# A change to a kernel

A Trainium2 kernel in Tile for eight cores. Each change is traced through the code before it is run; then its result is given, and at the end why.

## The inputs

From the reference program:

~~~python
kernel_name = 'mk_xattn_ffn_d1_seqx_r4_9a0e3e'
~~~

The reference program's inputs, by name, type and shape, before any split over the cores:

~~~text
x: bfloat16 [1, 2048, 256]
ctx_512: bfloat16 [1, 1601, 128]
L0_xattn_Wq: bfloat16 [256, 256]
L0_xattn_Wkv: bfloat16 [512, 128]
L0_xattn_Wo: bfloat16 [256, 256]
L0_ffn_kernel_router_DE: bfloat16 [256, 8]
L0_ffn_kernel_gating_EDF: bfloat16 [8, 256, 512]
L0_ffn_kernel_up_EDF: bfloat16 [8, 256, 512]
L0_ffn_kernel_down_EFD: bfloat16 [8, 512, 256]
~~~

## The kernel

This version passes the check below.

~~~python
import contextlib
import numpy as np
import concourse.bass as bass
from concourse import mybir
from concourse.masks import make_identity
from concourse.kernels.custom_comms.mesh import tile_mesh_allgather_device
F32 = mybir.dt.float32
BF = mybir.dt.bfloat16
ACT = mybir.ActivationFunctionType
ALU = mybir.AluOpType
T = 256
QB = 64
NB = T // QB
S = 1601
NJ = 12
E = 8
FF = 512
def input_shard_spec():
    return {"x": (None, ("core_a", "core_b", "hbm"), None)}
def _consts():
    c = np.zeros((128, 436), np.float32)
    p = np.arange(128)
    c[:, 0] = (p // 16) % 2 == 0
    c[:, 1] = (p // 16) % 2 == 1
    for h in range(8):
        c[:, 2 + h] = p // 16 == h
        c[:, 18 + 8 + h] = p // 16 == h
    for h in range(16):
        c[h, 34 + h % 2] = 1.0
        a = 164 + (h // 2) * 34 + (h % 2) * 17
        c[h, a:a + 17] = 1.0
    c[:, 36:164] = np.eye(128)
    return c
class _Buf:
    def __init__(self, pool):
        self.pool, self.users, self.left, self.t = pool, [], 0, None
class _Op:
    def __init__(self, eng, dur, fn, deps, p, acq, use, t):
        self.eng, self.dur, self.fn, self.p, self.acq, self.use, self.t = eng, dur, fn, p, acq, use, t
        self.deps = [d for d in deps if d is not None]
        self.outs, self.n, self.ready, self.end = [], len(self.deps), t, None
class _Sched:
    LAT = {("PE", "PE"): 0, ("DVE", "DVE"): 127, ("ACT", "ACT"): 30}
    def __init__(self, caps):
        self.caps, self.ops = dict(caps), []
    def op(self, eng, dur, fn, *deps, p=0.0, acq=None, use=(), t=0):
        o = _Op(eng, dur, fn, deps, p, acq, list(use), t)
        for d in o.deps:
            d.outs.append(o)
        for bf in o.use + ([acq] if acq else []):
            bf.users.append(o)
            bf.left += 1
        self.ops.append(o)
        return o
    def run(self):
        free = dict.fromkeys(("PE", "ACT", "DVE", "POOL"), 0)
        wait = {e: [o for o in self.ops if o.eng == e and o.n == 0] for e in free}
        now, running, order, todo = 0, [], [], len(self.ops)
        while todo or running:
            for e in free:
                if free[e] > now:
                    continue
                best = None
                for o in wait[e]:
                    if o.ready <= now and (o.acq is None or self.caps[o.acq.pool] > 0):
                        if best is None or o.p < best.p:
                            best = o
                if best is None:
                    continue
                wait[e].remove(best)
                if best.acq is not None:
                    self.caps[best.acq.pool] -= 1
                d = best.dur * (1.6 if e == "PE" and now < 7000 else 1)
                best.end = free[e] = now + d
                running.append(best)
                order.append(best)
                todo -= 1
            nxt = [o.end for o in running] + [o.ready for e in free for o in wait[e] if o.ready > now]
            assert nxt, "no operation can start"
            now = min(nxt)
            for o in [o for o in running if o.end <= now]:
                running.remove(o)
                for bf in o.use + ([o.acq] if o.acq else []):
                    bf.left -= 1
                    if bf.left == 0:
                        self.caps[bf.pool] += 1
                for c in o.outs:
                    c.n -= 1
                    c.ready = max(c.ready, o.end + self.LAT.get((o.eng, c.eng), 100))
                    if c.n == 0:
                        wait[c.eng].append(c)
        return order
def kernel(tc, ins, outs):
    nc = tc.nc
    x_d = ins["x"][0]
    z_d = ins["ctx_512"][0]
    wq_d, wkv_d, wo_d = ins["L0_xattn_Wq"], ins["L0_xattn_Wkv"], ins["L0_xattn_Wo"]
    wr_d = ins["L0_ffn_kernel_router_DE"]
    wg_d, wu_d, wd_d = (ins["L0_ffn_kernel_gating_EDF"], ins["L0_ffn_kernel_up_EDF"],
                        ins["L0_ffn_kernel_down_EFD"])
    out_d = outs[0][0]
    const_d = nc.inline_tensor(_consts(), name="kconsts")
    with contextlib.ExitStack() as st:
        cp = st.enter_context(tc.sbuf_pool(name="cp", bufs=1))
        wk = st.enter_context(tc.sbuf_pool(name="wk", bufs=2))
        ptp = st.enter_context(tc.sbuf_pool(name="ptp", bufs=12))
        ps_s = st.enter_context(tc.psum_pool(name="ps_s", bufs=2))
        ps_o = st.enter_context(tc.psum_pool(name="ps_o", bufs=1))
        ps_g = st.enter_context(tc.psum_pool(name="ps_g", bufs=2))
        ps_d = st.enter_context(tc.psum_pool(name="ps_d", bufs=1))
        ET = mybir.EngineType
        ordered = st.enter_context(contextlib.ExitStack())
        ordered.enter_context(tc.manual_schedule(engines={ET.PE, ET.Activation, ET.DVE}))
        sch = _Sched({"s": 2, "g": 2, "o": 1, "d": 1, "pt": 11})
        cur = [sch]
        def op(*a, **k):
            return cur[0].op(*a, **k)
        cst = cp.tile([128, 436], F32, name="cst")
        x_sb = cp.tile([128, 2, 256], BF, name="x_sb")
        z_sb = cp.tile([128, 13, 128], BF, name="z_sb")
        z64 = cp.tile([128, 128], BF, name="z64")
        wkv_sb = cp.tile([128, 4, 128], BF, name="wkv_sb")
        wq_sb = cp.tile([128, 2, 256], BF, name="wq_sb")
        wo_sb = cp.tile([128, 2, 256], BF, name="wo_sb")
        xr = x_d.rearrange("(t p) d -> p t d", p=128)
        wkvr = wkv_d.rearrange("(o p) l -> p o l", p=128)
        nc.sync.dma_start(out=x_sb[:, 0], in_=xr[:, 0])
        nc.scalar.dma_start(out=wkv_sb[:, 0], in_=wkvr[:, 0])
        nc.sync.dma_start(out=z_sb[:, 0:4, :], in_=z_d[0:512, :].rearrange("(p j) l -> p j l", p=128))
        nc.scalar.dma_start(out=wq_sb[:], in_=wq_d.rearrange("(o p) i -> p o i", p=128))
        nc.sync.dma_start(out=cst[:, 0:36], in_=const_d[:, 0:36])
        nc.sync.dma_start(out=z_sb[:, 4:12, :], in_=z_d[512:1536, :].rearrange("(p j) l -> p j l", p=128))
        nc.sync.dma_start(out=wkv_sb[:, 1:4], in_=wkvr[:, 1:4])
        nc.sync.dma_start(out=x_sb[:, 1], in_=xr[:, 1])
        nc.sync.dma_start(out=z64[0:64, :], in_=z_d[1536:1600, :])
        nc.sync.dma_start(out=z64[64:128, :], in_=z_d[1536:1600, :])
        nc.sync.dma_start(out=z_sb[0:1, 12, :], in_=z_d[1600:1601, :])
        nc.sync.dma_start(out=cst[:, 36:436], in_=const_d[:, 36:436])
        nc.sync.dma_start(out=wo_sb[:], in_=wo_d.rearrange("(o p) i -> p o i", p=128))
        x_res = cp.tile([64, NB, 256], BF, name="x_res")
        nc.sync.dma_start(out=x_res[:], in_=x_d.rearrange("(b p) d -> p b d", p=64))
        wr_b = cp.tile([128, 2, 8], BF, name="wr_b")
        nc.sync.dma_start(out=wr_b[:], in_=wr_d.rearrange("(k p) e -> p k e", p=128))
        wg = cp.tile([128, E, 2, FF], BF, name="wg")
        wu = cp.tile([128, E, 2, FF], BF, name="wu")
        wd = cp.tile([128, E, 4, 256], BF, name="wd")
        for e in range(E):
            nc.sync.dma_start(out=wg[:, e], in_=wg_d[e].rearrange("(k p) f -> p k f", p=128))
            nc.sync.dma_start(out=wu[:, e], in_=wu_d[e].rearrange("(k p) f -> p k f", p=128))
            nc.sync.dma_start(out=wd[:, e], in_=wd_d[e].rearrange("(f p) d -> p f d", p=128))
        vcopy = nc.vector.tensor_copy
        acopy = nc.scalar.copy
        def gbuf(shape, dt, name):
            return ps_g.tile(shape, dt, name=name, tag="g")
        def pe_evac(name, shape, dt, mm, evs, *deps, dur, p, t=0, pool="g", pe_p=None):
            bf = _Buf(pool)
            def go():
                bf.t = gbuf(shape, dt, name)
                mm(bf.t)
            m = op("PE", dur, go, *deps, p=p if pe_p is None else pe_p, acq=bf, t=t)
            return [op(e, d, (lambda f=f: f(bf.t)), m, p=pp, use=[bf]) for e, d, f, pp in evs]
        zz = cp.tile([128, 512], BF, name="zz")
        identb = cp.tile([128, 128], BF, name="identb")
        ident = cst[:, 36:164]
        nhalf = cp.tile([128, 2], F32, name="nhalf")
        onesb = cp.tile([128, 128], BF, name="onesb")
        tb = cp.tile([1, 1], F32, name="tb")
        V = cp.tile([128, NJ, 16, 17], BF, name="V")
        VL = cp.tile([128, 4, 2, 34], BF, name="VL")
        v1r = cp.tile([1, 16, 17], BF, name="v1r")
        Qp = [cp.tile([128, 2, T], BF, name=f"Qp{u}") for u in range(2)]
        Qz = [cp.tile([128, 4, 2, T], BF, name=f"Qz{u}") for u in range(2)]
        wr = cp.tile([128, 2, 8], F32, name="wr")
        o_zz = op("DVE", 280, lambda: nc.vector.memset(zz[:], 0.0), p=-9)
        op("ACT", 1400, lambda: nc.scalar.activation(tb[:], zz[0:1, 0:1], ACT.Exp), o_zz, p=-9, t=1400)
        o_id = op("POOL", 1700, lambda: make_identity(nc, identb[:]), p=-9)
        o_c = op("POOL", 170, lambda: (nc.gpsimd.memset(nhalf[:], -0.5), nc.gpsimd.memset(onesb[:], 1.0)), p=-8)
        o_qz0 = op("DVE", 1080, lambda: nc.vector.memset(Qz[0][:], 0.0), p=-8)
        def warm(n):
            dum = ps_d.tile([128, 512], F32, name="dum", tag="d")
            for _ in range(n):
                nc.tensor.matmul(dum[:], zz[:, 0:128], zz[:])
        op("PE", 1320, lambda: warm(5), o_zz, p=-9)
        xn = cp.tile([128, 2, 256], BF, name="xn")
        def ln1(t, arr, p):
            st1 = cp.tile([128, 6], F32, name=f"st1{t}")
            mv1 = cp.tile([128, 2], F32, name=f"mv1{t}")
            ve1 = cp.tile([128, 1], F32, name=f"ve1{t}")
            rs1 = cp.tile([128, 1], F32, name=f"rs1{t}")
            def f():
                nc.vector.bn_stats(st1[:], x_sb[:, t, :])
                nc.vector.bn_aggr(mv1[:], st1[:])
                nc.vector.tensor_scalar(ve1[:], mv1[:, 1:2], 1e-5, None, ALU.add)
            a = op("DVE", 740, f, p=p, t=arr)
            b = op("POOL", 505, lambda: nc.gpsimd.tensor_tensor(rs1[:], ve1[:], nhalf[:, 0:1], ALU.pow), a, o_c, p=-5)
            return op("DVE", 256, lambda: nc.vector.tensor_scalar(
                xn[:, t, :], x_sb[:, t, :], mv1[:, 0:1], rs1[:], ALU.subtract, ALU.mult), b, p=p)
        wkvT = cp.tile([128, 512], BF, name="wkvT")
        wqT = cp.tile([128, 2, 256], BF, name="wqT")
        zT = cp.tile([128, 13 * 128], BF, name="zT")
        zT1 = cp.tile([128, 1], BF, name="zT1")
        KT = [cp.tile([128, 13 * 128], BF, name=f"KT{u}") for u in range(2)]
        K1 = [cp.tile([128, 1], F32, name=f"K1{u}") for u in range(2)]
        xnT = cp.tile([128, 2, 256], BF, name="xnT")
        def tr4(src, n):
            def mm(ps):
                for i in range(n):
                    nc.tensor.transpose(ps[:, i * 128:(i + 1) * 128], src(i), identb[:])
            return mm
        def ztrans(c, eng, p, t):
            cp_ = acopy if eng == "ACT" else vcopy
            return pe_evac("pz", [128, 512], BF, tr4(lambda i: z_sb[:, 4 * c + i, :], 4),
                           [(eng, 478 if eng == "ACT" else 331, lambda ps: cp_(zT[:, c * 512:(c + 1) * 512], ps[:]), p)],
                           o_id, dur=264, p=p, t=t)[0]
        def kproj(u, c, eng, p, *deps):
            cp_ = acopy if eng == "ACT" else vcopy
            def mm(ps):
                nc.tensor.matmul(ps[:], wkvT[:, u * 128:(u + 1) * 128], zT[:, c * 512:(c + 1) * 512])
            return pe_evac("pk", [128, 512], F32, mm,
                           [(eng, 478 if eng == "ACT" else 598, lambda ps: cp_(KT[u][:, c * 512:(c + 1) * 512], ps[:]), p)],
                           *deps, dur=263, p=p)[0]
        def vproj(j0, p, *deps):
            def mm(ps):
                for i in range(2):
                    nc.tensor.matmul(ps[:, i, :], zT[:, (j0 + i) * 128:(j0 + i + 1) * 128], wkvT[:, 256:512])
            return pe_evac("pv", [128, 2, 256], F32, mm,
                           [("DVE", 598, lambda ps: vcopy(V[:, j0:j0 + 2, :, 0:16],
                                                          ps[:].rearrange("p i (h d) -> p i h d", d=16)), p)],
                           *deps, dur=263, p=p)[0]
        def xtrans(t, p, *deps):
            def mm(ps):
                for k in range(2):
                    nc.tensor.transpose(ps[:, k, :], xn[:, t, k * 128:(k + 1) * 128], identb[:])
            return pe_evac("px", [128, 2, 128], BF, mm,
                           [("DVE", 198, lambda ps: vcopy(xnT[:, :, t * 128:(t + 1) * 128], ps[:]), p)],
                           *deps, dur=132, p=p)[0]
        o_qz1 = op("POOL", 1735, lambda: nc.gpsimd.memset(Qz[1][:], 0.0), p=3)
        def qproj(u, t, p, *deps):
            ts = slice(t * 128, (t + 1) * 128)
            def mm(ps):
                for k in range(2):
                    nc.tensor.matmul(ps[:], wqT[:, k, u * 128:(u + 1) * 128], xnT[:, k, ts],
                                     start=(k == 0), stop=(k == 1))
            def ev(ps):
                for par in range(2):
                    nc.vector.tensor_scalar(Qp[u][:, par, ts], ps[:], cst[:, par:par + 1], None, ALU.mult)
            q = pe_evac("pqq", [128, 128], F32, mm, [("DVE", 516, ev, p)], *deps, dur=132, p=p)[0]
            def z():
                for g in range(4):
                    rs = slice(32 * g, 32 * g + 32)
                    nc.gpsimd.tensor_copy(Qz[u][rs, g, :, ts], Qp[u][rs, :, ts])
            return q, op("POOL", 1344, z, q, o_qz1 if u else o_qz0, p=t)
        J = -7.0
        o_xn0 = ln1(0, 2200, J)
        o_wk0 = pe_evac("pw", [128, 128], BF, tr4(lambda i: wkv_sb[:, 0, :], 1),
                        [("ACT", 158, lambda ps: acopy(wkvT[:, 0:128], ps[:]), J)], o_id, dur=66, p=J, t=2720)[0]
        o_z = [ztrans(0, "ACT", J, 3200)]
        o_xt0 = xtrans(0, J, o_xn0)
        def wq_mm(ps):
            for k in range(2):
                for o in range(2):
                    nc.tensor.transpose(ps[:, k, o * 128:(o + 1) * 128], wq_sb[:, o, k * 128:(k + 1) * 128], identb[:])
        o_wq = pe_evac("pq", [128, 2, 256], BF, wq_mm, [("DVE", 331, lambda ps: vcopy(wqT[:], ps[:]), J)],
                       o_id, dur=264, p=J, t=3650)[0]
        o_k = {(0, 0): kproj(0, 0, "ACT", J, o_wk0, o_z[0])}
        o_q = {(0, 0): qproj(0, 0, J, o_wq, o_xt0)}
        o_z.append(ztrans(1, "ACT", J + 1, 4700))
        jp = iter(range(1, 100))
        def nj():
            return 1 + next(jp) * 0.01
        o_k[0, 1] = kproj(0, 1, "DVE", J + 1, o_wk0, o_z[1])
        o_wkr = pe_evac("pwr", [128, 384], BF, tr4(lambda i: wkv_sb[:, i + 1, :], 3),
                        [("DVE", 265, lambda ps: vcopy(wkvT[:, 128:512], ps[:]), nj())], o_id, dur=198, p=nj(), t=5150)[0]
        o_z.append(ztrans(2, "DVE", nj(), 4700))
        o_k[0, 2] = kproj(0, 2, "DVE", nj(), o_wk0, o_z[2])
        o_q[1, 0] = qproj(1, 0, nj(), o_wq, o_xt0)
        o_k[1, 0] = kproj(1, 0, "DVE", nj(), o_wkr, o_z[0])
        o_v = {}
        o_v[0] = vproj(0, nj(), o_wkr, o_z[0])
        o_v[2] = vproj(2, nj(), o_wkr, o_z[0])
        o_k[1, 1] = kproj(1, 1, "DVE", nj(), o_wkr, o_z[1])
        o_v[4] = vproj(4, nj(), o_wkr, o_z[1])
        o_v[6] = vproj(6, nj(), o_wkr, o_z[1])
        o_k[1, 2] = kproj(1, 2, "DVE", nj(), o_wkr, o_z[2])
        o_v[8] = vproj(8, nj(), o_wkr, o_z[2])
        o_v[10] = vproj(10, nj(), o_wkr, o_z[2])
        o_vm = op("POOL", 848, lambda: nc.gpsimd.memset(V[:, :, :, 16:17], 1.0), p=1)
        def vlm():
            nc.gpsimd.memset(VL[:], 0.0)
            nc.gpsimd.memset(VL[0:64, :, 0, :].rearrange("p g (a c) -> p g a c", a=2)[:, :, :, 16:17], 1.0)
            nc.gpsimd.memset(VL[64:128, :, 1, :].rearrange("p g (a c) -> p g a c", a=2)[:, :, :, 16:17], 1.0)
            nc.gpsimd.memset(v1r[:], 1.0)
        o_vl = op("POOL", 600, vlm, p=2)
        o_wr = op("POOL", 136, lambda: nc.gpsimd.tensor_copy(wr[:], wr_b[:]), p=4, t=8200)
        woT = cp.tile([128, 2, 256], BF, name="woT")
        o_wo = []
        for o in range(2):
            wops = [cp.tile([128, 8, 16], BF, name=f"wop{o}{par}") for par in range(2)]
            def wcp(o=o, wops=wops):
                for par in range(2):
                    nc.gpsimd.tensor_copy(
                        wops[par][:], wo_sb[:, o, :].rearrange("p (r a d) -> p r a d", a=2, d=16)[:, :, par, :])
            c = op("POOL", 460, wcp, p=5, t=7700)
            def womm(ps, wops=wops):
                for par in range(2):
                    nc.tensor.transpose(ps[:, par, :], wops[par][:].rearrange("p r d -> p (r d)"), identb[:])
            o_wo.append(pe_evac("pw2", [128, 2, 128], BF, womm,
                                [("DVE", 198, lambda ps, o=o: vcopy(woT[:, :, o * 128:(o + 1) * 128], ps[:]), 3)],
                                c, o_id, dur=132, p=3)[0])
        V1 = cp.tile([16, 272], BF, name="V1")
        P1 = cp.tile([16, NB, 2, QB], BF, name="P1")
        kbs = [cp.tile([128, 16], BF, name=f"kb{u}") for u in range(2)]
        def lt_mm(ps):
            nc.tensor.transpose(ps[:, 0:128], z64[:], identb[:])
            nc.tensor.transpose(ps[:, 128:129], z_sb[0:1, 12, :], identb[0:1, 0:1])
        def lt_ev(ps):
            vcopy(zT[:, 1536:1664], ps[:, 0:128])
            vcopy(zT1[:], ps[:, 128:129])
        o_lt = pe_evac("pz3", [128, 256], BF, lt_mm, [("DVE", 200, lt_ev, nj())], o_id, dur=176, p=nj(), t=6300)[0]
        o_lk = []
        for u in range(2):
            def lk_mm(ps, u=u):
                nc.tensor.matmul(ps[:, 0:64], wkvT[:, u * 128:(u + 1) * 128], zT[:, 1536:1600])
                nc.tensor.matmul(ps[:, 64:65], wkvT[:, u * 128:(u + 1) * 128], zT1[:])
            def lk_ev(ps, u=u):
                vcopy(KT[u][:, 1536:1600], ps[:, 0:64])
                vcopy(K1[u][:], ps[:, 64:65])
                nc.vector.tensor_scalar(kbs[u][:], cst[:, 2 + 16 * u:18 + 16 * u], K1[u][:], None, ALU.mult)
            o_lk.append(pe_evac("pk3", [128, 65], F32, lk_mm, [("DVE", 470, lk_ev, nj())], o_lt, o_wkr, dur=70, p=nj())[0])
        def lv_mm(ps):
            nc.tensor.matmul(ps[:], zT[:, 1536:1664], wkvT[:, 256:512])
        def lv_ev(ps):
            for u in range(2):
                sl = slice(64 * u, 64 * u + 64)
                for a in range(2):
                    vcopy(VL[sl, :, u, 17 * a:17 * a + 16],
                          ps[sl, 128 * u:128 * u + 128].rearrange("p (g a d) -> p g a d", a=2, d=16)[:, :, a, :])
        o_lv = pe_evac("pv3", [128, 256], F32, lv_mm, [("DVE", 520, lv_ev, nj())], o_lt, o_wkr, o_vl, dur=131, p=nj())[0]
        o_v1r = pe_evac("pv1", [1, 256], F32, lambda ps: nc.tensor.matmul(ps[:], zT1[:], wkvT[:, 256:512]),
                        [("DVE", 390, lambda ps: vcopy(v1r[:, :, 0:16], ps[:].rearrange("p (h d) -> p h d", d=16)), nj())],
                        o_lt, o_wkr, o_vl, dur=180, p=nj())[0]
        o_v1 = pe_evac("pv1b", [16, 272], F32,
                       lambda ps: nc.tensor.matmul(ps[:], onesb[0:1, 0:16], v1r[:].rearrange("p h d -> p (h d)")),
                       [("DVE", 400, lambda ps: nc.vector.tensor_tensor(V1[:], ps[:], cst[0:16, 164:436], ALU.mult), 3)],
                       o_v1r, o_c, dur=200, p=3)[0]
        o_xt1 = xtrans(1, 3, ln1(1, 5600, 3))
        for u in range(2):
            o_q[u, 1] = qproj(u, 1, 3, o_wq, o_xt1)
        p1 = cp.tile([16, T], F32, name="p1")
        def k1_mm(ps):
            n = 0
            for u in range(2):
                for par in range(2):
                    nc.tensor.matmul(ps[:], kbs[u][:], Qp[u][:, par, :], start=(n == 0), stop=(n == 3))
                    n += 1
        o_p1e = pe_evac("ps1", [16, 256], F32, k1_mm,
                        [("ACT", 264, lambda ps: nc.scalar.activation(p1[:], ps[:], ACT.Exp, scale=0.25), 0)],
                        *o_lk, *[o_q[u, t][0] for u in range(2) for t in range(2)], dur=540, p=3)[0]
        def p1_ev():
            for par in range(2):
                nc.vector.tensor_scalar(P1[:, :, par, :], p1[:].rearrange("p (b q) -> p b q", b=NB),
                                        cst[0:16, 34 + par:35 + par], None, ALU.mult)
        o_p1 = op("DVE", 400, p1_ev, o_p1e, p=3)
        slots = [(b, s) for b in range(NB) for s in range(25)]
        banks = [(k, g) for k in range(25) for g in (0, 2, 1, 3)]
        tiles = [banks[i:i + 2] for i in range(0, 100, 2)]
        N_T = len(tiles)
        def scores(tl, mode, ps):
            for i in range(4):
                for bi, (k, g) in enumerate(tl):
                    b, s = slots[4 * k + i]
                    rows = {32: slice(32 * g, 32 * g + 32), 64: slice(64 * (g // 2), 64 * (g // 2) + 64),
                            128: slice(0, 128)}[mode]
                    r0 = rows.start
                    cols = slice(b * QB, (b + 1) * QB)
                    for u, keys, po in ([(s // 12, slice(s % 12 * 128, s % 12 * 128 + 128), 0)] if s < 24 else
                                        [(0, slice(1536, 1600), 0), (1, slice(1536, 1600), 64)]):
                        rhs = Qp[u][rows, :, cols] if mode == 32 else Qz[u][rows, g, :, cols]
                        nk = keys.stop - keys.start
                        nc.tensor.matmul(ps[po:po + nk, bi, i], KT[u][rows, keys], rhs, tile_position=(r0, po))
        o_exp, b_pt = [], []
        for ti, tl in enumerate(tiles):
            mode = 32 if ti < 4 else (128 if 13 <= ti < 22 else 64)
            bs, bp = _Buf("s"), _Buf("pt")
            deps, left = set(), 0
            for k, g in tl:
                for i in range(4):
                    b, s = slots[4 * k + i]
                    for u in ([s // 12] if s < 24 else [0, 1]):
                        q = o_q[u, b // 2]
                        deps |= {q[0] if mode == 32 else q[1], o_k[u, s % 12 // 4] if s < 24 else o_lk[u]}
                    left += s == 24
            def go(tl=tl, mode=mode, bs=bs):
                bs.t = ps_s.tile([128, 2, 4, 2, 64], F32, name="ps", tag="s")
                scores(tl, mode, bs.t)
            so = op("PE", (528 if mode == 128 else 373) + 55 * left, go, *deps, p=0 + ti * 0.001, acq=bs)
            def ex(bs=bs, bp=bp):
                bp.t = ptp.tile([128, 2, 4, 128], BF, name="ptile")
                nc.scalar.activation(bp.t[:].rearrange("p a b c -> p (a b c)"),
                                     bs.t[:].rearrange("p a b c d -> p (a b c d)"), ACT.Exp, scale=0.25)
            o_exp.append(op("ACT", 904, ex, so, p=2 + ti * 0.001, acq=bp, use=[bs]))
            b_pt.append(bp)
        o_bufs = [_Buf("o") for _ in range(NB)]
        o_av = {b: [] for b in range(NB)}
        for ti, tl in enumerate(tiles):
            per = {}
            for bi, (k, g) in enumerate(tl):
                for i in range(4):
                    b, s = slots[4 * k + i]
                    per.setdefault(b, []).append((s, g, bi, i))
            for b, items in per.items():
                deps = {o_exp[ti], o_vm}
                for s, g, bi, i in items:
                    deps.add(o_lv if s == 24 else o_v[s % 12 // 2 * 2])
                first = not o_av[b]
                def go(b=b, items=items, ti=ti, first=first):
                    if first:
                        o_bufs[b].t = ps_o.tile([128, 8, 34], F32, name="o_ps", tag="o")
                    o = o_bufs[b].t
                    for s, g, bi, i in items:
                        pslot = b_pt[ti].t[:, bi, i, :]
                        if s < 24:
                            u, j = divmod(s, 12)
                            pr = 4 * u + g
                            nc.tensor.matmul(o[:, pr, :], pslot,
                                             V[:, j, 2 * pr:2 * pr + 2, :].rearrange("p a c -> p (a c)"),
                                             start=first, stop=False, skip_group_check=True)
                            first = False
                        else:
                            nc.tensor.matmul(o[:].rearrange("p (u g) c -> p u g c", u=2)[:, :, g, :], pslot,
                                             VL[:, g, :, :], start=False, stop=False, skip_group_check=True)
                o_av[b].append(op("PE", 26 * len(items), go, *deps, *o_av[b][:1], p=20 + ti * 0.01,
                                  acq=o_bufs[b] if first else None,
                                  use=[b_pt[ti]] + ([] if first else [o_bufs[b]])))
        every = [cp.tile([64, 8, 258 if b == NB - 1 else 256], BF, name=f"every{b}") for b in range(NB)]
        rall = cp.tile([128, NB, 8], F32, name="rall")
        rcl = cp.tile([128, NB * 8], F32, name="rcl")
        rok = cp.tile([128, NB * 8], BF, name="rok")
        nok = cp.tile([64, 1], F32, name="nok")
        C = -3.0
        def chain(b, o_in=None):
            last = b == NB - 1
            t_ = {}
            def wt(name, shape, dt, bufs=2):
                if name not in t_:
                    t_[name] = wk.tile(shape, dt, name=name, bufs=bufs)
                return t_[name]
            def fin_o():
                nc.tensor.matmul(o_bufs[b].t[:].rearrange("p r c -> p (r c)"), P1[:, b].rearrange("p a q -> p (a q)"),
                                 V1[:], start=False, stop=True, skip_group_check=True)
            x = o_in or op("PE", 140, fin_o, *o_av[b], o_p1, o_v1, p=C, use=[o_bufs[b]])
            def norm():
                r, on, o = rall[:, b], wt("on", [128, 8, 16], F32), o_bufs[b].t
                for a in range(2):
                    sl = slice(64 * a, 64 * a + 64)
                    nc.vector.reciprocal(r[sl, :], o[sl, :, 17 * a + 16])
                for a in range(2):
                    sl = slice(64 * a, 64 * a + 64)
                    nc.vector.tensor_tensor(on[sl, :, :], o[sl, :, 17 * a:17 * a + 16],
                                            r[sl, :].unsqueeze(2).to_broadcast([64, 8, 16]), ALU.mult)
            x = op("DVE", 680, norm, x, p=C, use=[o_bufs[b]])
            fl = None
            if last and o_in is None:
                rf = rall[:].rearrange("p b r -> p (b r)")
                def safe():
                    nc.vector.tensor_scalar(rcl[:], rf, 1e19, 1e20, ALU.max, ALU.min)
                    nc.vector.tensor_tensor(rok[:], rcl[:], rf, ALU.is_equal)
                fl = op("DVE", 330, safe, x, p=4)
                fl = pe_evac("pfl", [64, NB * 8], F32, lambda ps: nc.tensor.matmul(ps[:], onesb[:, 0:64], rok[:]),
                             [("DVE", 130, lambda ps: nc.vector.tensor_reduce(
                                 nok[:], ps[:], mybir.AxisListType.X, ALU.add), 1)], fl, dur=90, p=1)[0]
            def pt_mm(ps):
                nc.tensor.transpose(ps[:], t_["on"][:].rearrange("p r d -> p (r d)"), ident)
            def pt_ev(ps):
                oT = wt("oT", [128, 2, 128], BF)
                vcopy(oT[:, 0, :], ps[:])
                nc.vector.tensor_tensor(oT[:, 1, :], ps[:], oT[:, 0, :], ALU.subtract)
            x = pe_evac("pt", [128, 128], F32, pt_mm, [("DVE", 527, pt_ev, C)], x, dur=131, p=C)[0]
            def wo_mm(ps):
                n = 0
                for hl in range(2):
                    for a in range(2):
                        nc.tensor.matmul(ps[:], t_["oT"][:, hl, 64 * a:64 * a + 64], woT[:, a, :],
                                         start=(n == 0), stop=(n == 3))
                        n += 1
            def wo_ev(ps):
                x1 = wt("x1", [64, 256], F32, 4)
                st2, mv2, ve2 = wt("st2", [64, 6], F32), wt("mv2", [64, 2], F32), wt("ve2", [64, 1], F32)
                nc.vector.tensor_tensor(x1[:], ps[:], x_res[:, b, :], ALU.add)
                nc.vector.bn_stats(st2[:], x1[:])
                nc.vector.bn_aggr(mv2[:], st2[:])
                nc.vector.tensor_scalar(ve2[:], mv2[:, 1:2], 1e-5, None, ALU.add)
            x = pe_evac("pw3", [64, 256], F32, wo_mm, [("DVE", 1200, wo_ev, C)], x, *o_wo, dur=530, p=C)[0]
            x = op("POOL", 505, lambda: nc.gpsimd.tensor_tensor(
                wt("rs2", [64, 1], F32)[:], t_["ve2"][:], nhalf[0:64, 0:1], ALU.pow), x, o_c, p=C)
            x = op("DVE", 323, lambda: nc.vector.tensor_scalar(
                wt("xn2", [64, 256], F32)[:], t_["x1"][:], t_["mv2"][:, 0:1], t_["rs2"][:], ALU.subtract, ALU.mult), x, p=C)
            def px_mm(ps):
                for k in range(2):
                    nc.tensor.transpose(ps[:, k, :], t_["xn2"][:, k * 128:(k + 1) * 128], cst[0:64, 36:100])
            x, xb = pe_evac("px2", [128, 2, 64], F32, px_mm,
                            [("DVE", 198, lambda ps: vcopy(wt("xT", [128, 2, 64], F32)[:], ps[:]), C - 0.1),
                             ("DVE", 198, lambda ps: vcopy(wt("xTb", [128, 2, 64], BF, 4)[:], ps[:]), C)],
                            x, dur=132, p=C)
            def pr_mm(ps):
                for k in range(2):
                    nc.tensor.matmul(ps[:], t_["xT"][:, k, :], wr[:, k, :], start=(k == 0), stop=(k == 1))
            def r1(ps):
                nc.vector.max(wt("m8", [64, 8], F32)[:], ps[:])
                nc.vector.tensor_scalar(wt("nm", [64, 1], F32)[:], t_["m8"][:, 0:1], -0.5, None, ALU.mult)
                vcopy(wt("lg", [64, 8], F32)[:], ps[:])
            x = pe_evac("pr", [64, 8], F32, pr_mm, [("DVE", 345, r1, C)], x, o_wr, dur=250, p=C)[0]
            x = op("ACT", 130, lambda: nc.scalar.activation(
                wt("te", [64, 8], F32)[:], t_["lg"][:], ACT.Tanh, scale=0.5, bias=t_["nm"][:]), x, p=-1)
            def r2():
                td, pe, sm, p8 = (wt("td", [64, 8], F32), wt("pe", [64, 8], F32), wt("sm", [64, 1], F32),
                                  wt("p8", [64, 8], F32))
                nc.vector.tensor_scalar(td[:], t_["te"][:], -1.0, 1.0, ALU.mult, ALU.add)
                nc.vector.reciprocal(td[:], td[:])
                nc.vector.scalar_tensor_tensor(pe[:], t_["te"][:], 1.0, td[:], ALU.add, ALU.mult, accum_out=sm[:])
                nc.vector.max(p8[:], pe[:])
                nc.vector.reciprocal(sm[:], sm[:])
                nc.vector.scalar_tensor_tensor(wt("dp", [64, 1], F32)[:], p8[:, 0:1], p8[:, 1:2], sm[:],
                                               ALU.subtract, ALU.mult)
            x = op("DVE", 1180, r2, x, p=C)
            x = op("ACT", 94, lambda: nc.scalar.activation(
                wt("t2", [64, 2], F32)[:, 0:1], t_["dp"][:], ACT.Tanh, scale=0.5), x, p=-1)
            def r3():
                f = 1.0 if last else 0.5
                t2, wa, wb, w = t_["t2"], wt("wa", [64, 8], F32), wt("wb", [64, 8], F32), wt("w", [64, 8], BF)
                nc.vector.tensor_scalar(t2[:, 1:2], t2[:, 0:1], -0.5 * f, 0.5 * f, ALU.mult, ALU.add)
                nc.vector.tensor_scalar(wa[:], t_["lg"][:], t_["m8"][:, 0:1], t2[:, 0:1], ALU.is_ge, ALU.mult)
                nc.vector.tensor_scalar(wb[:], t_["lg"][:], t_["m8"][:, 1:2], t2[:, 1:2], ALU.is_ge, ALU.mult)
                nc.vector.scalar_tensor_tensor(w[:], wa[:], f, wb[:], ALU.mult, ALU.add)
            x = op("DVE", 850, r3, x, p=C)
            x = op("DVE" if last else "POOL", 602 if last else 995, lambda: (nc.vector if last else nc.gpsimd).tensor_tensor(
                wt("wdg", [64, 8, 64], BF)[:], identb[0:64, 0:64].unsqueeze(1).to_broadcast([64, 8, 64]),
                t_["w"][:].unsqueeze(2).to_broadcast([64, 8, 64]), ALU.mult), x, p=C)
            def xw_ev(k):
                def f(ps):
                    nc.vector.tensor_tensor(wt("xw", [128, 2, 8, 64], BF, 4)[:, k], ps[:],
                                            t_["xTb"][:, k, :].unsqueeze(1).to_broadcast([128, 8, 64]), ALU.mult)
                return f
            xws = pe_evac("pwb", [128, 8, 64], F32, lambda ps: nc.tensor.matmul(
                ps[:].rearrange("p e t -> p (e t)"), onesb[0:64, :], t_["wdg"][:].rearrange("p e t -> p (e t)")),
                [("DVE", 602, xw_ev(0), C), ("DVE", 602, xw_ev(1), C)], x, xb, dur=263, p=C)
            bd = _Buf("d")
            F = 30 + 5 * b
            prev, sh, o_down = [], {}, []
            for e in range(E):
                if last and e % 8 in (0, 1, 2, 3, 6, 7):
                    new = e % 2 == 0
                    bg = sh.setdefault(e // 2, _Buf("s"))
                else:
                    new, bg = True, _Buf("g")
                h = {}
                def pg(bg=bg, e=e):
                    return bg.t[:, e % 2].rearrange("p (a f) c q -> p a (f c) q", a=2) if bg.pool == "s" else bg.t
                def gate(e=e, bg=bg, new=new, pg=pg):
                    if new:
                        bg.t = (ps_s.tile([128, 2, 4, 2, 64], F32, name="pg3", tag="s") if bg.pool == "s" else
                                gbuf([128, 2, 4, 64], F32, "pg"))
                    for f in range(4):
                        for k in range(2):
                            nc.tensor.matmul(pg()[:, 0, f, :], wg[:, e, k, f * 128:(f + 1) * 128], t_["xTb"][:, k, :],
                                             start=(k == 0), stop=(k == 1))
                def up(e=e, pg=pg):
                    for f in range(4):
                        for k in range(2):
                            nc.tensor.matmul(pg()[:, 1, f, :], wu[:, e, k, f * 128:(f + 1) * 128],
                                             t_["xw"][:, k, e, :], start=(k == 0), stop=(k == 1))
                def act(h=h, pg=pg):
                    h["th"] = wk.tile([128, 4, 64], F32, name="th", bufs=6)
                    if last:
                        nc.scalar.activation(h["th"][:], pg()[:, 0], ACT.Silu)
                    else:
                        nc.scalar.activation(h["th"][:], pg()[:, 0], ACT.Tanh, scale=0.5)
                def prod(h=h, pg=pg):
                    a = h["th"]
                    if not last:
                        a = wk.tile([128, 4, 64], F32, name="a")
                        nc.vector.scalar_tensor_tensor(a[:], h["th"][:], 1.0, pg()[:, 0], ALU.add, ALU.mult)
                    h["h"] = wk.tile([128, 4, 64], BF, name="h", bufs=8)
                    nc.vector.tensor_tensor(h["h"][:], a[:], pg()[:, 1], ALU.mult)
                def down(e=e, h=h):
                    if e == 0:
                        bd.t = ps_d.tile([128, 2, 64], F32, name="pd", tag="d")
                    for dd in range(2):
                        for f in range(4):
                            nc.tensor.matmul(bd.t[:, dd, :], wd[:, e, f, dd * 128:(dd + 1) * 128], h["h"][:, f, :],
                                             start=(e == 0 and f == 0 and dd == 0), stop=(e == E - 1 and f == 3),
                                             skip_group_check=True)
                gdeps = [xb] + ([] if last else xws) + ([o_exp[-1]] if last else []) + ([] if new else [prev[-1]])
                og = op("PE", 264, gate, *gdeps, p=F + 2 + e * 0.01, acq=bg if new else None, use=[] if new else [bg])
                prev.append(og)
                ou = op("PE", 264, up, og, *xws, p=F + 1 + e * 0.01, use=[bg])
                oa = op("ACT", 264, act, og, ou if not last else None, p=1 if not last else 3, use=[bg])
                oh = op("DVE", 335 if last else 800, prod, oa, ou, p=5, use=[bg])
                o_down.append(op("PE", 264, down, oh, *o_down[:1], p=F + e * 0.01,
                                 acq=bd if e == 0 else None, use=[] if e == 0 else [bd]))
            x = op("DVE", 198, lambda: vcopy(wt("ds", [128, 2, 64], F32)[:], bd.t[:]), *o_down, p=C + 0.5, use=[bd])
            def pf_mm(ps):
                for dd in range(2):
                    nc.tensor.transpose(ps[:, dd * 128:(dd + 1) * 128], t_["ds"][:, dd, :], ident)
            def pf_ev(ps):
                n = 258 if last else 256
                Y = wt(f"Y{n}", [64, n], BF)
                if last:
                    nc.vector.tensor_scalar(Y[:, 256:258], nok[:].to_broadcast([64, 2]), -1.0, 128.0 * NB * 8,
                                            ALU.mult, ALU.add)
                nc.vector.tensor_tensor(Y[:, 0:256], ps[:], t_["x1"][:], ALU.add)
                tile_mesh_allgather_device(tc, every[b][:], Y[:], "R p f -> S p R f", replica_groups=[list(range(8))])
                nc.sync.dma_start(out=out_d.rearrange("(r b p) d -> b p r d", r=8, p=64)[b], in_=every[b][:, :, 0:256])
            pe_evac("pf", [64, 256], F32, pf_mm, [("DVE", 335, pf_ev, C + 0.5)], x, fl, dur=264, p=C + 0.5)
        for b in range(NB):
            chain(b)
        for o in sch.run():
            o.fn()
        ordered.close()
        bad = cp.tile([1, 1], F32, name="bad")
        badi = cp.tile([1, 1], mybir.dt.int32, name="badi")
        nc.vector.tensor_reduce(bad[:], every[NB - 1][0:1, :, 256], mybir.AxisListType.X, ALU.max)
        nc.vector.tensor_scalar(badi[:], bad[:], 1.0, None, ALU.min)
        flag = nc.values_load(badi[0:1, 0:1], min_val=0, max_val=1)
        VS = cp.tile([65, 16, 17], BF, name="VS")
        with tc.If(flag > 0):
            for u in range(2):
                vcopy(KT[u][:, 1600:1601], K1[u][:])
            vcopy(zT[:, 1600:1601], zT1[:])
            pv = gbuf([65, 256], F32, "pvs")
            nc.tensor.matmul(pv[:], zT[:, 1536:1601], wkvT[:, 256:512])
            vcopy(VS[:, :, 0:16], pv[:].rearrange("p (h d) -> p h d", d=16))
            nc.vector.memset(VS[:, :, 16:17], 1.0)
            for b in range(NB):
                cols = slice(b * QB, (b + 1) * QB)
                o = ps_o.tile([128, 8, 34], F32, name="o_ps", tag="o")
                for pr in range(8):
                    u, g = divmod(pr, 4)
                    qs = wk.tile([128, 128], BF, name="qs")
                    vcopy(qs[:].rearrange("p (a q) -> p a q", a=2), Qz[u][:, g, :, cols])
                    m2 = wk.tile([128, 2], F32, name="m2")
                    for c in range(2):
                        n = 1024 if c == 0 else 577
                        ps = ps_s.tile([128, 1024], F32, name="pm", tag="s")
                        for k0 in range(0, n, 512):
                            k1 = min(k0 + 512, n)
                            nc.tensor.matmul(ps[:, k0:k1], qs[:], KT[u][:, c * 1024 + k0:c * 1024 + k1])
                        nc.vector.reduce_max(m2[:, c:c + 1], ps[:, 0:n], mybir.AxisListType.X)
                    m = wk.tile([128, 1], F32, name="m")
                    mh = wk.tile([128, 1], BF, name="mh")
                    ml = wk.tile([128, 1], F32, name="ml")
                    mhf = wk.tile([128, 1], F32, name="mhf")
                    nc.vector.tensor_tensor(m[:], m2[:, 0:1], m2[:, 1:2], ALU.max)
                    vcopy(mh[:], m[:])
                    vcopy(mhf[:], mh[:])
                    nc.vector.tensor_tensor(ml[:], m[:], mhf[:], ALU.subtract)
                    dg = wk.tile([128, 2, 128], BF, name="dg")
                    nc.vector.tensor_scalar(dg[:, 0], ident, mhf[:], -1.0, ALU.mult, ALU.mult)
                    nc.vector.tensor_scalar(dg[:, 1], ident, ml[:], -1.0, ALU.mult, ALU.mult)
                    for js in (range(0, 8), range(8, 13)):
                        ps = ps_s.tile([128, 8, 128], F32, name="pse", tag="s")
                        pt = ptp.tile([128, 8, 128], BF, name="ptile")
                        for i, j in enumerate(js):
                            nk = 128 if j < NJ else 65
                            nc.tensor.matmul(ps[0:nk, i], KT[u][:, j * 128:j * 128 + nk], qs[:], start=True, stop=False)
                            for d in range(2):
                                nc.tensor.matmul(ps[0:nk, i], onesb[:, 0:nk], dg[:, d], start=False, stop=(d == 1))
                        nf = sum(j < NJ for j in js)
                        nc.scalar.activation(pt[:, 0:nf], ps[:, 0:nf], ACT.Exp, scale=0.25)
                        if nf < len(js):
                            nc.scalar.activation(pt[0:65, nf], ps[0:65, nf], ACT.Exp, scale=0.25)
                        for i, j in enumerate(js):
                            vs = V[:, j, 2 * pr:2 * pr + 2, :] if j < NJ else VS[:, 2 * pr:2 * pr + 2, :]
                            nc.tensor.matmul(o[:, pr, :], pt[0:128 if j < NJ else 65, i],
                                             vs.rearrange("p a c -> p (a c)"), start=(pr == 0 and j == 0),
                                             stop=(pr == 7 and j == NJ), skip_group_check=True)
                o_bufs[b].t = o
                cur[0] = _Sched({})
                chain(b, op("DVE", 0, lambda: None))
                for q in cur[0].ops:
                    q.fn()
~~~

## The check

Each version is built for the chip and then run in the instruction-level simulator with its race detector on. The run must end, and the outputs must be finite and agree with the reference within bounds. A version can fail by a data race, a semaphore race, a deadlock, NaN or inf, wrong values, a read of memory that it has not written, or a refusal by the build. The simulator fills memory that was never written with NaN and refuses most reads of bytes that still belong to an earlier tile. Tile gives a tile its slot at its first write; tiles of one tag take their slots in the order in which the code first writes them, while other ready work may be reordered; a deadlock over slots is found when the kernel is built.

## Change 1, to the kernel above

~~~diff
--- before.py
+++ after.py
@@ -53,7 +53,7 @@
         self.ops.append(o)
         return o
     def run(self):
-        free = dict.fromkeys(("PE", "ACT", "DVE", "POOL"), 0)
+        free = dict.fromkeys(("PE", "ACT", "DVE", "POOL", "GATHER"), 0)
         wait = {e: [o for o in self.ops if o.eng == e and o.n == 0] for e in free}
         now, running, order, todo = 0, [], [], len(self.ops)
         while todo or running:
@@ -432,7 +432,11 @@
                 o_av[b].append(op("PE", 26 * len(items), go, *deps, *o_av[b][:1], p=20 + ti * 0.01,
                                   acq=o_bufs[b] if first else None,
                                   use=[b_pt[ti]] + ([] if first else [o_bufs[b]])))
-        every = [cp.tile([64, 8, 258 if b == NB - 1 else 256], BF, name=f"every{b}") for b in range(NB)]
+        every = [cp.tile([64, 8, 256], BF, name=f"every{b}") for b in range(NB)]
+        unsafe = cp.tile([64, 2], BF, name="unsafe")
+        unsafes = cp.tile([64, 8, 2], BF, name="unsafes")
+        bad = cp.tile([1, 1], F32, name="bad")
+        badi = cp.tile([1, 1], mybir.dt.int32, name="badi")
         rall = cp.tile([128, NB, 8], F32, name="rall")
         rcl = cp.tile([128, NB * 8], F32, name="rcl")
         rok = cp.tile([128, NB * 8], BF, name="rok")
@@ -459,16 +463,25 @@
                     nc.vector.tensor_tensor(on[sl, :, :], o[sl, :, 17 * a:17 * a + 16],
                                             r[sl, :].unsqueeze(2).to_broadcast([64, 8, 16]), ALU.mult)
             x = op("DVE", 680, norm, x, p=C, use=[o_bufs[b]])
-            fl = None
             if last and o_in is None:
                 rf = rall[:].rearrange("p b r -> p (b r)")
                 def safe():
                     nc.vector.tensor_scalar(rcl[:], rf, 1e19, 1e20, ALU.max, ALU.min)
                     nc.vector.tensor_tensor(rok[:], rcl[:], rf, ALU.is_equal)
+                def share(ps):
+                    nc.vector.tensor_reduce(nok[:], ps[:], mybir.AxisListType.X, ALU.add)
+                    nc.vector.tensor_scalar(unsafe[:], nok[:].to_broadcast([64, 2]), -1.0, 128.0 * NB * 8,
+                                            ALU.mult, ALU.add)
+                    tile_mesh_allgather_device(tc, unsafes[:], unsafe[:], "R p f -> S p R f",
+                                               replica_groups=[list(range(8))])
                 fl = op("DVE", 330, safe, x, p=4)
                 fl = pe_evac("pfl", [64, NB * 8], F32, lambda ps: nc.tensor.matmul(ps[:], onesb[:, 0:64], rok[:]),
-                             [("DVE", 130, lambda ps: nc.vector.tensor_reduce(
-                                 nok[:], ps[:], mybir.AxisListType.X, ALU.add), 1)], fl, dur=90, p=1)[0]
+                             [("DVE", 330, share, 1)], fl, dur=90, p=1)[0]
+                ga = op("GATHER", 6000, lambda: None, fl)
+                def count():
+                    nc.vector.tensor_reduce(bad[:], unsafes[0:1, :, 0], mybir.AxisListType.X, ALU.max)
+                    nc.vector.tensor_scalar(badi[:], bad[:], 1.0, None, ALU.min)
+                op("DVE", 350, count, ga, p=8)
             def pt_mm(ps):
                 nc.tensor.transpose(ps[:], t_["on"][:].rearrange("p r d -> p (r d)"), ident)
             def pt_ev(ps):
@@ -603,24 +616,16 @@
                 for dd in range(2):
                     nc.tensor.transpose(ps[:, dd * 128:(dd + 1) * 128], t_["ds"][:, dd, :], ident)
             def pf_ev(ps):
-                n = 258 if last else 256
-                Y = wt(f"Y{n}", [64, n], BF)
-                if last:
-                    nc.vector.tensor_scalar(Y[:, 256:258], nok[:].to_broadcast([64, 2]), -1.0, 128.0 * NB * 8,
-                                            ALU.mult, ALU.add)
-                nc.vector.tensor_tensor(Y[:, 0:256], ps[:], t_["x1"][:], ALU.add)
+                Y = wt("Y", [64, 256], BF)
+                nc.vector.tensor_tensor(Y[:], ps[:], t_["x1"][:], ALU.add)
                 tile_mesh_allgather_device(tc, every[b][:], Y[:], "R p f -> S p R f", replica_groups=[list(range(8))])
-                nc.sync.dma_start(out=out_d.rearrange("(r b p) d -> b p r d", r=8, p=64)[b], in_=every[b][:, :, 0:256])
-            pe_evac("pf", [64, 256], F32, pf_mm, [("DVE", 335, pf_ev, C + 0.5)], x, fl, dur=264, p=C + 0.5)
+                nc.sync.dma_start(out=out_d.rearrange("(r b p) d -> b p r d", r=8, p=64)[b], in_=every[b][:])
+            pe_evac("pf", [64, 256], F32, pf_mm, [("DVE", 335, pf_ev, C + 0.5)], x, dur=264, p=C + 0.5)
         for b in range(NB):
             chain(b)
         for o in sch.run():
             o.fn()
         ordered.close()
-        bad = cp.tile([1, 1], F32, name="bad")
-        badi = cp.tile([1, 1], mybir.dt.int32, name="badi")
-        nc.vector.tensor_reduce(bad[:], every[NB - 1][0:1, :, 256], mybir.AxisListType.X, ALU.max)
-        nc.vector.tensor_scalar(badi[:], bad[:], 1.0, None, ALU.min)
         flag = nc.values_load(badi[0:1, 0:1], min_val=0, max_val=1)
         VS = cp.tile([65, 16, 17], BF, name="VS")
         with tc.If(flag > 0):
~~~

### Trace

1. The hunks in order.
 (a) `free` in `_Sched.run` gains a fifth key, `"GATHER"`.
 (b) Every `every[b]` is `[64, 8, 256]`. New `cp` tiles are `unsafe [64, 2]`, `unsafes [64, 8, 2]`, and `bad`, `badi`, which move up.
 (c) In `chain`, `fl = None` goes. `share` replaces the lone `tensor_reduce`, computes `unsafe` and starts a gather of it. A `GATHER` op `ga` of 6000 and a DVE op `count` follow.
 (d) `pf_ev` uses one tag `Y` of `[64, 256]`. The output DMA takes all of `every[b]`, and `pf` no longer depends on `fl`.
 (e) After `ordered.close()` the flag computation is gone, and `values_load` remains.

2. The new scheduler key. `wait` is built from `free`, so `wait["GATHER"]` exists. `ga` has `n = 1`, and when `share` ends `wait[c.eng].append(c)` finds the key. `LAT.get(..., 100)` covers the pairs that touch GATHER. `ga.fn` is `lambda: None`, so the replay `o.fn()` emits nothing. `ga.acq` is None, so `caps` is not consulted. While `ga` runs, its end is in `nxt`, so the assert holds. In the fallback, `cur[0] = _Sched({})` is only listed, never run, and the block under `if last and o_in is None` is skipped there because `o_in` is an op. Closed.

3. Is a removed name still used? `fl = None` was read by `pe_evac("pf", ..., x, fl, ...)`, which now ends `x, dur=264`. The remaining `fl` is assigned before `ga` reads it, inside the same `if`. `n` in `pf_ev` is gone together with its uses. `bad` and `badi` are defined before `chain` is called and are still in scope at `values_load`. Closed.

4. Flag values. `rok` is `[128, 32]` of 0 or 1. The matmul with `onesb[:, 0:64]` gives each of 32 columns the count 128 on 64 partitions, and `tensor_reduce` gives 4096 when all are good. `unsafe = 4096 * -1 + 128.0 * 4 * 8 = 0`. One bad entry gives 1, and any integer from 1 to 4096 stays above zero and at least 1 after rounding to bf16. `max` over eight ranks then `min` with 1.0 gives 0 or 1 in `badi`. This is the arithmetic of the old column 256.

5. Operand legality. `tensor_reduce` reads PSUM `ps` as its only tensor input and writes SBUF F32. `tensor_scalar` reads `nok[:].to_broadcast([64, 2])` and writes bf16 to SBUF, as in the old lines. `count` reads `unsafes[0:1, :, 0]`, shape `[1, 8]`, step 2 elements, a free-axis reduction on one partition. The reduction is a max into F32, so no low-precision accumulation arises. Element addresses are multiples of 2 bytes. Closed.

6. Initialisation. `unsafe` is written whole, 64 by 2, before the gather reads it. The pattern `"R p f -> S p R f"` with R = 8, p = 64, f = 2 fills all of `[64, 8, 2]`. `count` reads partition 0, column 0 of all eight ranks. `every[b]` is filled with 8 by 256 columns, and the output DMA reads exactly those. `Y[:]` is written whole by one `tensor_tensor`. No stale column remains.

7. Does `count` have a real order behind the gather, given that `ga` emits nothing? `ga` only spaces the op list. The order comes from Tile: `count` reads `unsafes`, which the helper call in `share` writes, and `share` precedes `count` in the list through `share -> ga -> count`. The old code likewise had a DVE `tensor_reduce` read a gathered tile, and the output DMA reads `every[b]` on the same dependency. The helper's body is not printed; the reliance on its destination being tracked is unchanged in kind. No wait on a hand-made semaphore is added.

8. Can `count` stall DVE for ever? It waits for seven peers' `unsafe`. All cores run one list. On each, DVE order has `share` before `count`, and the helper call is traced in `share`. What precedes `share` is `safe`, the `pfl` matmul and the `norm` of b = 3, all local, plus any earlier gathers in the same place on every core. If DVE is held at `count` on core 0, each peer still reaches its own `share` first, since nothing ahead of it depends on core 0's later work. The gather of b = 3 may fall after `count` in the list, but `count` needs none of it. No cycle closes.

9. Could other DVE work held behind `count` be needed by the flag gather? The gather needs `unsafe`, already written, and whatever the helper issues outside the three manual engines. Such work is traced at `share`; Pool ops queued ahead could include the chain's `rs2` power, whose `ve2` comes from DVE. A cycle would need Tile to put a Pool op that depends on DVE work after `count` ahead of the gather's issue. A schedule laid out in dependency order has no place for that: `count` cannot be placed before the gather, and such a Pool op cannot be placed before `count`. Closed on those dependencies.

10. Slots of `Y`. Formerly tag `Y256` had three tiles on two slots and `Y258` had one. Now tag `Y` has four on two slots: the `Y` of b = 2 waits for the gather of b = 0 to read its source, and that of b = 3 for b = 1. Those gathers were issued in earlier `pf_ev` calls on all cores. The fallback adds four more in sequence, each after earlier gathers. The waits run backwards only.

11. Did the op list change enough to upset other `wk` tags? `share` costs 330 in place of 130 at p = 1, `count` is p = 8, behind the `prod` ops at p = 5, and `pf` of b = 3 loses one dependency that ended long before. The tags `oT`, `x1`, `th`, `h` keep their counts, and the change falls after `norm` of b = 3. A shift of some hundred nanoseconds between chain 2's tail and chain 3 is possible. Tiles older by two chains were released by ops that the chain order already put ahead. A small residue stays, since the full list is not computed by hand.

12. Bank use. `pfl` still holds one `g` buffer, with `use=[bf]` on `share`, and the only PSUM read in `share` is the first instruction. `count` touches no PSUM. No new sharing of a bank arises.

13. The If. `values_load` reads `badi`, written by `count`, which `sch.run()` must emit because `todo` counts it; it comes before `ordered.close()`. All cores hold the same eight flags, so the branch is uniform. Previously the flag also implied that gather 3 had arrived. Now gather 3 can be in flight when the flag loads. In a taken branch, `every[b]` is rewritten by a later gather, and Tile tracks the earlier output DMA's read of it. In an untaken branch the output DMA still waits for gather 3. Nothing else used that implication.

14. Gather size. Each partition sends 4 bytes. The Trainium skill's DMA page gives line rate from 512 B up and describes smaller writes as read-modify-write inside the DMA engine, which is a matter of speed for a plain copy. It also warns about accumulating DMAs racing neighbours; nothing here accumulates. Ranks write adjacent 4-byte pieces of one `unsafes` row, disjoint bytes. Any minimum size in the helper is not printed.

15. Space. `every[3]` shrinks by 32 bytes per partition, and the `Y258` slots, 516 bytes each, vanish. The new tiles are 4 and 32 bytes before padding. No growth.

16. Weighing. No fault that is certain was found. The riskiest new access is `count`'s read of `unsafes` inside the manually ordered DVE stream; it is closed by `ga = op("GATHER", 6000, lambda: None, fl)` followed by `op("DVE", 350, count, ga, p=8)`, which put the read after the gather in trace order. What remains is the unseen helper on a 4-byte row and a shifted list. The forecast is that the version passes.

Verdict before the run: it passes the check (chance of passing: 80 in 100).

### Result

The version deadlocked.

~~~text
concourse.bass_interp.DeadlockException: Deadlock detected!
Tile h_2607 (needed by I-2608, InstTensorTensor from kernel.py::597) is waiting for a slot of tag 'h' (without tag= or offset=, a tile's tag is its name) of pool 'wk' (bufs=8); all of that tag's slots are held by h_2350, h_2381, h_2453, h_2484, h_2517, h_2540, h_2563, h_2586.
If the tiles on a line above must be live at the same time, raise bufs= for their tag or give some of them another tag.
Core 0, ins I-2619, InstMatmult from kernel.py::603 deadlocked waiting for instruction I-2608, InstTensorTensor from kernel.py::597 to complete in instruction I-2619
Core 0, ins I-2620, InstMatmult from kernel.py::603 deadlocked waiting for instruction I-2608, InstTensorTensor from kernel.py::597 to complete in instruction I-2620
Core 0, ins I-2620, InstMatmult from kernel.py::603 deadlocked waiting for instruction I-2619, InstMatmult from kernel.py::603 to start in instruction I-2620
Core 0, ins I-2621, InstMatmult from kernel.py::603 deadlocked waiting for instruction I-2620, InstMatmult from kernel.py::603 to start in instruction I-2621
Core 0, ins I-2624, InstMatmult from kernel.py::603 deadlocked waiting for instruction I
~~~

## Trying a fix

The message says that the product at I-2608 needs tile h_2607 while eight others hold all of tag `h`, and that down matmult I-2619 waits for I-2608. PE follows the replayed list, so the holders' downs must come after I-2619. A chain writes only eight `h` tiles, so nine live tiles span chains. `_Sched` has no count for `h`; equal `p=5` lets a later chain's products go first, while its downs need the sole `d` buffer, kept until `ds`. Which tiles are whose is likely only, and the message is cut. Lengthening `share` to 330 and adding `count` likely moved the list past eight. A repair can give slots for any overlap: 4 chains of 8 make 32. A cap of eight in `_Sched` could strand an earlier chain's product.

~~~diff
--- before.py
+++ after.py
@@ -594,5 +594,5 @@
                         a = wk.tile([128, 4, 64], F32, name="a")
                         nc.vector.scalar_tensor_tensor(a[:], h["th"][:], 1.0, pg()[:, 0], ALU.add, ALU.mult)
-                    h["h"] = wk.tile([128, 4, 64], BF, name="h", bufs=8)
+                    h["h"] = wk.tile([128, 4, 64], BF, name="h", bufs=NB * E)
                     nc.vector.tensor_tensor(h["h"][:], a[:], pg()[:, 1], ALU.mult)
                 def down(e=e, h=h):
~~~

Each of the 32 `h` tiles of the main list gets its own slot, so no product there waits for a down. The list itself is unchanged. The cost is 24 slots of 512 bytes, 12 KiB per partition; a hand total near 191,000 bytes stays below the usable 208 KiB, though the helper's own space is unseen. Tag `th` stays within six, since each live one holds one of six expert places in PSUM. Another hidden slot wait is the remaining risk. Chance of passing: 84 in 100.

The patched version passed the check.

The run confirms that no slot wait is left that can never end once `h` has 32 slots; it was not made on a chip. It does not show which chains own the nine tiles, nor which change of duration or dependency moved the order; the try guessed at both, as likely. The patch cures the fault and keeps the whole change, giving up 12 KiB per partition. `_Sched` still leaves the other `wk` tags uncounted, which is the place to mend if their `bufs` or the list change.

## Why change 1 failed

The order on PE and DVE is fixed by `tc.manual_schedule` from `_Sched.run`, so a slot wait that this order cannot satisfy is never resolved by reordering. Its capacities are `{"s": 2, "g": 2, "o": 1, "d": 1, "pt": 11}`, and `prod` acquires nothing. In the passing kernel the same lines were safe only because the modelled order happened to fit eight `h` slots; no capacity or dependency held it there. `pf` without `fl` is one more edit that may have moved it.

On a chip. The build stops while the instructions are being ordered, so no program exists and nothing reaches a chip.

The trace in hindsight. Step 11 failed: "The tags `oT`, `x1`, `th`, `h` keep their counts" and "Tiles older by two chains were released by ops that the chain order already put ahead". The counts are indeed unchanged, but they were taken for unchanged lifetimes; that the list frees eight `h` tiles in time was assumed. Replaying `run()` with the new durations, counting live `h` tiles, would have shown the ninth; the step itself admitted that the list was not computed.

Step 8's "No cycle closes" covered only the gather, not slots. Step 2 checked the new key and the assert but not what `caps` omits. Step 16 ranked `count` as the riskiest access and carried the uncounted list only as a residue. The patched version needs no such count for `h` in the main list, since `NB * E` covers every order of it.

To carry over. When a change alters durations, priorities or dependencies in a list scheduler that fixes engine order, count the live tiles of every tag whose `bufs` the scheduler's capacities do not model, against the new order. A count above `bufs` is a deadlock only where the releases themselves wait, through the fixed order or a dependency, for the instruction that needs the new tile; otherwise it is only a wait.
